# A change to a kernel

A Trainium2 kernel in raw Bass. Each change is traced through the code before it is run; then its result is given, and at the end why.

## The inputs

From the reference program:

~~~python
kernel_name = 'mk_hybrid_d1_jaxref_r8_20dd0f'
~~~

The reference program's inputs, by name, type and shape:

~~~text
L0_attn_a_x: float32 [16, 256, 128]
L0_attn_a_Wq: float32 [128, 128]
L0_attn_a_bq: float32 [128]
L0_attn_a_Wk: float32 [128, 128]
L0_attn_a_bk: float32 [128]
L0_attn_a_Wv: float32 [128, 128]
L0_attn_a_bv: float32 [128]
L0_attn_a_Wo: float32 [128, 128]
L0_attn_a_bo: float32 [128]
L0_attn_b_c_attn_w: float32 [128, 384]
L0_attn_b_c_attn_b: float32 [384]
L0_attn_b_c_proj_w: float32 [128, 128]
L0_attn_b_c_proj_b: float32 [128]
L0_ffn_gate_w: float32 [64, 128]
L0_ffn_gate_bias: float32 [64]
L0_ffn_Wg: float32 [64, 88, 128]
L0_ffn_Wu: float32 [64, 88, 128]
L0_ffn_Wd: float32 [64, 128, 88]
L0_ffn_Sg: float32 [176, 128]
L0_ffn_Su: float32 [176, 128]
L0_ffn_Sd: float32 [128, 176]
~~~

## The kernel

This version passes the check below. Parts that the changes do not touch are left out, as marked.

~~~python
from contextlib import ExitStack
import numpy as np
import concourse.bass as bass
from concourse import mybir
F32 = mybir.dt.float32
F32R = mybir.dt.float32r
F16 = mybir.dt.float16
BF16 = mybir.dt.bfloat16
I32 = mybir.dt.int32
ACT = mybir.ActivationFunctionType
ALU = mybir.AluOpType
AX = mybir.AxisListType
P = 128
D = 128
# ... lines 15 to 19 left out
HEADS, HD = 16, 8
QUADS = HEADS // 4
EXPERTS, INNER = 64, 88
# ... lines 23 to 30 left out
NSUBS = TOKENS // P
PAIRS = NSUBS // 2
# ... lines 33 to 40 left out
MTILES = 368
# ... lines 42 to 50 left out
XS, WS, HS, TS = 64.0, 16.0, 16.0, 64.0
# ... lines 52 to 57 left out
def moe_constants(pool, g, made, iota, steps, part):
# ... lines 59 to 67 left out
    if part in (1, 2):
# ... lines 69 to 71 left out
        then(pool.affine_select(out=t, in_=t, compare_op=ALU.is_gt, fill=0.0, base=0, pattern=[[1, EXPERTS]],
                                channel_multiplier=-1))
        then(pool.memset(quadrant(g.same_half, h, h), 1.0))
        for k in range(2):
            t = quadrant(g.same_expert, h, k)
            then(pool.memset(t, 1.0))
            then(pool.affine_select(out=t, in_=t, compare_op=ALU.is_equal, fill=0.0, base=0,
                                    pattern=[[-1, EXPERTS]], channel_multiplier=1))
    if part == 3:
        t = quadrant(g.first_half, 0, 1)
        then(pool.memset(t, 1.0))
        then(pool.affine_select(out=t, in_=t, compare_op=ALU.is_equal, fill=0.0, base=0, pattern=[[-1, EXPERTS]],
                                channel_multiplier=1))
    if part == 4:
        then(pool.memset(g.ones16[:], 1.0))
        then(pool.memset(g.tri16[:], 1.0))
        then(pool.affine_select(out=g.tri16[:], in_=g.tri16[:], compare_op=ALU.is_ge, fill=0.0, base=0,
                                pattern=[[1, P]], channel_multiplier=-1))
        then(pool.affine_select(out=g.tri16[:], in_=g.tri16[:], compare_op=ALU.not_equal, fill=float(FAR), base=0,
                                pattern=[[1, P]], channel_multiplier=-1))
    if part == 5:
        then(pool.iota(iota, pattern=[[1, MTILES]], base=0, channel_multiplier=0))
# ... lines 94 to 106 left out
def layernorm(nc, g, tag, logits, ins=None, masks=False):
    with ExitStack() as ctx:
        def sb(n, s, d=F32): return ctx.enter_context(nc.sbuf_tensor(f"{tag}_{n}", s, d))
        sem = g.sems(tag)
# ... lines 111 to 115 left out
        centred, squared, var_ready, log_ready, rstd_ready, normed, hi_ready, lo_ready = (
            sem(n) for n in ("centred", "squared", "var_ready", "log_ready", "rstd_ready", "normed", "hi_ready", "lo_ready"))
        if logits:
            logits_ready = sem("logits_ready")
        if masks:
            made = sem("made")
        if first:
# ... lines 123 to 125 left out
            loaded, weights_hi, bias_sum, weights_lo = (
                sem(n) for n in ("loaded", "weights_hi", "bias_sum", "weights_lo"))
            LOADS = 6 + 2 * QUADS * 4
            flow_hi, flow_lo, flow_bias = sem("flow_hi"), sem("flow_lo"), sem("flow_bias")
# ... lines 130 to 145 left out
        def _(pe):
# ... lines 147 to 171 left out
            if first:
                pe.wait_ge(loaded, 16 * LOADS)
                pe.matmul(g.bank[5][:, 0:1], g.wo_b[:], bv[:], start=True, stop=True).then_inc(bias_sum, 1)
        @block.scalar
        def _(act):
            act.preload_act_table_set("natural_log_exp_and_others")
            if first:
                act.activation(w16[:, 0, :], g.wqkv_a[:], ACT.Copy, scale=WS).then_inc(flow_hi, 1)
            for n in range(NTILES + 2):
# ... lines 181 to 185 left out
                if 1 <= n <= NTILES:
# ... lines 187 to 194 left out
                    act.activation(rstd[:, m % 2, :], log[:, m % 2, :], ACT.Exp, scale=-0.5).then_inc(rstd_ready, 1)
                if first and n == 3:
                    act.activation(g.bias_hi[:], g.bias[:], ACT.Copy)
                    act.activation(bias16[:], g.bias[:], ACT.Copy).then_inc(flow_bias, 1)
                if first and n == 6:
# ... lines 200 to 202 left out
                    act.activation(g.w16[:, 0, 2, :], wv[:], ACT.Copy, scale=WS).then_inc(weights_hi, 1)
# ... lines 204 to 206 left out
        def _(dve):
            if first:
                dve.wait_ge(flow_hi, 1)
                dve.scalar_tensor_tensor(w16[:, 1, :], g.wqkv_a[:], WS, w16[:, 0, :], ALU.mult, ALU.subtract).then_inc(flow_lo, 1)
# ... lines 211 to 234 left out
            if first:
                dve.wait_ge(bias_sum, 1)
                dve.tensor_tensor(g.bo_sum[:], g.bank[5][:, 0:1], g.bo_b[:], ALU.add).then_inc(weights_lo, 1)
        @block.gpsimd
        def _(pool):
# ... lines 240 to 244 left out
            for m in range(NTILES):
                if masks and m == 0:
# ... lines 247 to 249 left out
                    then(pool.affine_select(out=edge, in_=edge, compare_op=ALU.is_ge, fill=NEG, base=0,
                                            pattern=[[0, 2], [-1, P]], channel_multiplier=1))
                pool.wait_ge(normed, m + 1)
                pool.tensor_scalar(g.xh[:, m * TILE:(m + 1) * TILE], xn[:, m % 3, :], XS, None, ALU.mult).then_inc(hi_ready, 1)
def routing(nc, g, tag):
    with ExitStack() as ctx:
        def sb(n, s, d=F32): return ctx.enter_context(nc.sbuf_tensor(f"{tag}_{n}", s, d))
        sem = g.sems(tag)
        N = NSUBS * EXPERTS
# ... lines 259 to 275 left out
        (scored, chain, turned, copied, picked_ready, ranked, counted, runs_ready, before_ready, start_ready, place_ready,
         gate_up, silu_done, up_copied, h_ready, down_done, added) = (
             sem(n) for n in ("scored", "chain", "turned", "copied", "picked_ready", "ranked", "counted", "runs_ready",
# ... lines 279 to 287 left out
        def _(act):
            for k in range(4):
                act.activation(scores[:, k * 512:(k + 1) * 512], g.bank[4 + k], ACT.Sigmoid,
                               scale=1.0 / (XS * WS)).then_inc(scored, 1)
            def turned_rows(k):
                act.wait_ge(turned, k + 1)
                act.activation(g.xw[:, 4 * k:4 * k + 4, :].rearrange("p b c -> p (b c)"), g.bank[k % 2].bitcast(F16),
                               ACT.Copy).then_inc(copied, 1)
            def taken(u):
# ... lines 297 to 299 left out
                act.activation(silu[u % 3][:], ps_gate[u % 2][0:INNER, :], ACT.Silu, scale=1.0 / (XS * WS)).then_inc(silu_done, 1)
                if u >= 3:
                    act.wait_ge(h_ready, u - 2)
                act.activation(up[u % 3][:], ps_up[u % 2][0:INNER, :], ACT.Copy, scale=1.0 / (XS * WS)).then_inc(up_copied, 1)
# ... lines 304 to 322 left out
        def _(dve):
# ... lines 324 to 383 left out
            for half, cols in enumerate((FIRST, SECOND)):
# ... lines 385 to 395 left out
                dve.tensor_scalar(picked[:, cols], work[:, cols], NEG / 2, None, ALU.is_lt).then_inc(picked_ready, 1)
# ... lines 397 to 416 left out
        def _(pe):
# ... lines 418 to 426 left out
            def gate(u):
# ... lines 428 to 431 left out
                for ps, a, free in ((ps_gate[u % 2], 0, silu_done), (ps_up[u % 2], 2 * INNER, up_copied)):
                    if u >= 2:
                        pe.wait_ge(free, u - 1)
                    w_hi, w_lo = g.sgu[:, c, a:a + INNER], g.sgu[:, c, a + INNER:a + 2 * INNER]
# ... lines 436 to 479 left out
def dispatch(nc, g, tag):
    with ExitStack() as ctx:
        def sb(n, s, d=F32): return ctx.enter_context(nc.sbuf_tensor(f"{tag}_{n}", s, d))
        sem = g.sems(tag)
        N = NSUBS * EXPERTS
        scores, picked, runs, before, ends = g.scores, g.picked, g.runs, g.before, g.ends
# ... lines 486 to 489 left out
        halves = sb("halves", [P, 2, PAIRS, P], F16)
        upto, base, delta, block64 = (sb(n, [P, PAIRS]) for n in ("upto", "base", "delta", "block64"))
        summed = sb("summed", [P, 3, PAIRS])
        both, first, used = (summed[:, k, :] for k in range(3))
# ... lines 494 to 506 left out
        (offsets_ready, pick_ready, rows_ready, sent_act, padded, chain, tiles_ready,
         owner_ready, parts_ready, passed_ready, table_parts, table_copied, seen_ready,
         latest_made, latest_ready, origin_ready, masked, total_ready, weighed, hi_ready, lo_ready, wT_ready, wT_copied,
         spot_ready, looked, compared, product_ready, sent_dve, bounds_ready) = (
             sem(n) for n in ("offsets_ready", "pick_ready", "rows_ready", "sent_act", "padded", "chain",
# ... lines 512 to 515 left out
        written = [sem(f"written{k}") for k in range(SLOTS)]
# ... lines 517 to 645 left out
        def _(act):
            def weights_taken(r):
# ... lines 648 to 651 left out
                act.activation((g.w_hi, g.w_lo)[h][:, 8 * u:8 * u + 8, :].rearrange("p q t -> p (q t)"), ps_wT, ACT.Copy).then_inc(wT_copied, 1)
            for k in range(K):
# ... lines 654 to 659 left out
                act.activation(sent[:, c, :], ps_rows[k % 2], ACT.Copy).then_inc(sent_act, 1)
                if k == 40:
                    act.wait_ge(weighed, 1)
                    act.activation(hi, scores[:], ACT.Copy).then_inc(hi_ready, 1)
# ... lines 664 to 667 left out
        def _(pool):
            pool.iota(spot_i[:], pattern=[[TILE_RUNS * P, CHUNKS], [1, TILE_RUNS]], base=0, channel_multiplier=TILE_RUNS).then_inc(spot_ready, 1)
# ... lines 670 to 683 left out
            pool.tensor_tensor(w3, w3, total[:].unsqueeze(2).to_broadcast([P, NSUBS, EXPERTS]), ALU.mult).then_inc(weighed, 1)
            shape = [P, TILE_RUNS, NSUBS]
            for k in range(CHUNKS):
                pool.wait_ge(compared, k + 1)
                pool.tensor_tensor(seen[:], seen[:], table[:, k, 1, :].unsqueeze(1).to_broadcast(shape), ALU.mult).then_inc(seen_ready, 1)
# ... lines 689 to 691 left out
        def _(dve):
# ... lines 693 to 700 left out
            def choose(b):
# ... lines 702 to 704 left out
                dve.tensor_tensor(pick[:, b % 4, :, 0:LOCAL], ps_z[b % 2].unsqueeze(1).to_broadcast([P, RUN, LOCAL]),
                                  nth4[:].unsqueeze(2).to_broadcast([P, RUN, LOCAL]), ALU.is_equal).then_inc(pick_ready, 1)
# ... lines 707 to 712 left out
            def aside(b):
                if b == 0:
                    dve.wait_ge(product_ready, SMALL_PRODUCT)
                    link(dve.tensor_copy(summed[:], ps_summed))
                    link(dve.tensor_tensor_scan(upto[:], g.ones[:, 0:PAIRS], both, 0.0, ALU.mult, ALU.add))
# ... lines 718 to 720 left out
                elif b == 1:
                    link(dve.tensor_tensor(base[:], upto[:], both, ALU.subtract))
                    link(dve.tensor_tensor(base[:], first, base[:], ALU.add))
                    link(dve.tensor_tensor(over[:], g.local_run[:, 4:5].to_broadcast([P, PAIRS]), used, ALU.is_ge))
                    link(dve.tensor_scalar(over[:], over[:], 65536.0, g.local_run[:, 4:5], ALU.mult, ALU.add))
                elif b == 2:
# ... lines 727 to 730 left out
                    dve.tensor_scalar(passed[:], g.ramp[0:EXPERTS, :], tile1[0:EXPERTS, 0:1], None, ALU.is_ge).then_inc(passed_ready, 1)
                    link(dve.tensor_scalar(ofs[:, 0:MTILES], g.ramp[:], tile0[:, 0:1], None, ALU.is_ge))
                    link(dve.scalar_tensor_tensor(ofs[:, 0:MTILES], g.ramp[:], tile1[:, 0:1], ofs[:, 0:MTILES], ALU.is_lt, ALU.mult))
                elif b == 3:
                    link(dve.tensor_scalar(tile0[:], tile0[:], float(TILE_RUNS), None, ALU.mult))
                    link(dve.tensor_scalar(places[:, 0, :], base[:], tile0[:, 0:1], None, ALU.add))
# ... lines 737 to 770 left out
                elif b == 13:
# ... lines 772 to 775 left out
                    dve.tensor_tensor(g.row[:, :, 0:4], where[:], g.local_run[:, 0:4].unsqueeze(1).to_broadcast([P, PAIRS, 4]), ALU.add)
# ... lines 777 to 783 left out
                if b in (14, 15, 17):
# ... lines 785 to 790 left out
                    dve.tensor_tensor(seen[:], spot[:, k, :].unsqueeze(2).to_broadcast(seen_shape),
                                      table[:, k, 0, :].unsqueeze(1).to_broadcast(seen_shape), ALU.is_ge).then_inc(compared, 1)
# ... lines 793 to 809 left out
            link(dve.memset(ofs[:, MTILES:], 0.0))
# ... lines 811 to 816 left out
def experts(nc, g, tag):
    with ExitStack() as ctx:
        def sb(n, s, d=F32): return ctx.enter_context(nc.sbuf_tensor(f"{tag}_{n}", s, d))
        sem = g.sems(tag)
# ... lines 821 to 826 left out
        ps_T, ps_gate, ps_up, ps_out = ([g.bank[2 * k], g.bank[2 * k + 1]] for k in range(4))
        (turned, xT_ready, gate_done, up_done, silu_done, h_ready, hh_ready, hl_ready, down_done, y_ready) = (
            sem(n) for n in ("turned", "xT_ready", "gate_done", "up_done", "silu_done", "h_ready", "hh_ready",
                             "hl_ready", "down_done", "y_ready"))
        yh_ready = sem("yh_ready")
        loaded = [sem(f"loaded{k}") for k in range(4)]
        stored = [sem(f"stored{k}") for k in range(4)]
# ... lines 834 to 844 left out
        def _(pe):
# ... lines 846 to 870 left out
            for s in range(G + 3):
# ... lines 872 to 884 left out
                if 1 <= s <= G:
                    m_ = s - 1
                    pe.wait_ge(xT_ready, m_ + 1)
                    for ps, k, free, done in ((ps_gate, 0, silu_done, gate_done), (ps_up, 2, h_ready, up_done)):
# ... lines 889 to 894 left out
                        m.then_inc(done, 1)
# ... lines 896 to 916 left out
        def _(act):
            for s in range(G + 2):
                if s < G:
# ... lines 920 to 922 left out
                    act.activation(xT[s % 3][:], ps_T[s % 2].bitcast(F16).rearrange("p (h j r) -> p h r j", h=2, j=RUN),
                                   ACT.Copy).then_inc(xT_ready, 1)
                if 1 <= s <= G:
# ... lines 926 to 929 left out
                    act.activation(h[m % 3][:], ps_gate[m % 2][0:INNER, :], ACT.Silu, scale=1.0 / (XS * WS)).then_inc(silu_done, 1)
                if s >= 2:
# ... lines 932 to 935 left out
                    act.activation(hh[m % 3][:], h[m % 3][:], ACT.Copy).then_inc(hh_ready, 1)
        @block.vector
        def _(dve):
            for s in range(G + 4):
                if 1 <= s <= G:
# ... lines 941 to 943 left out
                    dve.scalar_tensor_tensor(h[m % 3][:], ps_up[m % 2][0:INNER, :], HS / (XS * WS), h[m % 3][:], ALU.mult,
                                             ALU.mult).then_inc(h_ready, 1)
                if s >= 4:
# ... lines 947 to 951 left out
                    dve.tensor_scalar(y[m % 4][:, :, 0, :], out, YS / (WS * HS), None, ALU.mult).then_inc(yh_ready, 1)
                    dve.wait_ge(yh_ready, m + 1)
                    dve.scalar_tensor_tensor(y[m % 4][:, :, 1, :], out, YS / (WS * HS), y[m % 4][:, :, 0, :], ALU.mult,
# ... lines 955 to 974 left out
def combine(nc, g, tag, out_dram):
    with ExitStack() as ctx:
        def sb(n, s, d=F32): return ctx.enter_context(nc.sbuf_tensor(f"{tag}_{n}", s, d))
        sem = g.sems(tag)
# ... lines 979 to 983 left out
        ps_tail = g.bank[0]
        ps_block = [g.psum[:, 512:1280], g.psum[:, 1536:2304]]
        ps_out = [g.bank[5 + k][:, 0:P] for k in range(3)]
        tail_made, block_made, tail_copied, block_copied, tail_back, block_back, tail_summed, summed, added, stored, unit_made = (
            sem(n) for n in ("tail_made", "block_made", "tail_copied", "block_copied", "tail_back", "block_back",
                             "tail_summed", "summed", "added", "stored", "unit_made"))
        tail_read = [sem(f"tail_read{k}") for k in range(2)]
        read = [sem(f"read{k}") for k in range(6)]
# ... lines 992 to 1008 left out
        def _(pe):
            def tables(out, n, b, at, half):
# ... lines 1011 to 1013 left out
                pe.matmul(out[:, n:n + P], own, g.w_hi[half, b // 2, :], start=True, stop=True)
                return pe.matmul(out[:, 2 * n:2 * n + P], own, g.w_lo[half, b // 2, :], start=True, stop=True)
# ... lines 1016 to 1063 left out
        def _(act):
            def copy_block(b):
# ... lines 1066 to 1068 left out
                act.activation(weight[:, b % 2, :, :], ps_block[b % 2].rearrange("p (k t) -> p k t", k=3)[:, 1:3, :],
                               ACT.Copy).then_inc(block_copied, 1)
            def take(b):
                act.wait_ge(summed, b + 1)
                act.activation(g.x_res[:, b * P:(b + 1) * P], ps_out[b % 3], ACT.Copy, scale=1.0 / (TS * YS)).then_inc(added, 1)
            for q in range(PAIRS):
# ... lines 1075 to 1077 left out
                act.activation(weight_t[:], ps_tail[:, P:3 * P].rearrange("p (k t) -> p k t", k=2), ACT.Copy).then_inc(tail_copied, 1)
                copy_block(2 * q)
                if q == 0:
                    act.activation(unit[:], g.ident[:], ACT.Copy, scale=TS * YS).then_inc(unit_made, 1)
# ... lines 1082 to 1089 left out
        def _(dve):
            def select(out, offset, weights, n):
                for j in range(RUN):
                    i = dve.scalar_tensor_tensor(out[:, j, :, :], offset.unsqueeze(1).to_broadcast([P, 2, n]), float(j), weights,
# ... lines 1094 to 1108 left out
                for n in range(NTILES):
                    at = slice(n * TILE, (n + 1) * TILE)
                    sp.wait_ge(added, NSUB * (n + 1))
                    sp.dma_start(out_dram[:, at], g.x_res[:, at]).then_inc(stored, 16)
                sp.wait_ge(stored, 16 * NTILES)
def flow_attention(nc, g, ins, tag):
    with ExitStack() as ctx:
        def sb(n, s, d=F32): return ctx.enter_context(nc.sbuf_tensor(f"{tag}_{n}", s, d))
        sem = g.sems(tag)
        w16, bias16, unit, eps = g.wqkv16, g.bias16, g.unit, g.flow_eps
        early = sb("early", [P, NTILES])
        qk = sb("qk", [P, 2, 4, 2 * D])
        qke = sb("qke", [P, 4, 2 * D])
        dots = [sb(f"dots{k}", [P, 8 * D]) for k in range(2)]
# ... lines 1123 to 1129 stand in the diff
        invn = sb("invn", [P, 4, 2 * HEADS])
        cons = sb("cons", [P, 4, 2 * HEADS])
        cs = sb("cs", [P, 4, HEADS])
        alloc = sb("alloc", [P, 4, HEADS])
        comp = sb("comp", [P, 4, HEADS])
        ps_qk = ps_cum = g.psum[:, 0:1024]
# ... lines 1136 to 1145 stand in the diff
        PER = EXPERTS // NTILES
        COLS = PER * INNER
        w_stage = [sb("wg_stage", [P, COLS]), sb("wu_stage", [P, COLS])]
# ... lines 1149 to 1156 stand in the diff
        def cols(s):
            t, b = s // 2, s % 2
            return slice(b * SEQ + t * P, b * SEQ + (t + 1) * P)
        @block.sync
        def _(sp):
            sp.dma_start(s_stage[:, 0, :], ins["wg"][:, ROUTED:]).then_inc(s_loaded, 16)
            sp.dma_start(s_stage[:, 1, :], ins["wu"][:, ROUTED:]).then_inc(s_loaded, 16)
            sp.dma_start(g.sd[:], ins["wd"][ROUTED:, :].rearrange("(e p) d -> p e d", p=INNER)).then_inc(s_loaded, 16)
            for i in range(N):
                if i >= 1:
                    sp.wait_ge(w_lo, 3 * i)
                sp.dma_start(w_stage[0][:], ins["wg"][:, i * COLS:(i + 1) * COLS]).then_inc(w_loaded, 16)
                sp.dma_start(w_stage[1][:], ins["wu"][:, i * COLS:(i + 1) * COLS]).then_inc(w_loaded, 16)
                sp.dma_start(d_stage[:], ins["wd"][i * COLS:(i + 1) * COLS, :].rearrange("(e p) d -> p e d", p=INNER)).then_inc(w_loaded, 16)
            sp.wait_ge(cleared, 1)
            for k in range(PAIRS):
                rows = slice(DUMP + k * P, DUMP + (k + 1) * P)
                sp.dma_start(g.y_table[rows, :], zero[:]).then_inc(zeroed, 16)
            sp.wait_ge(zeroed, 16 * PAIRS)
        @block.tensor
        def _(pe):
            def running(out, src):
                pe.matmul(out[0], g.tri[:], src[0], start=True, stop=True)
                pe.matmul(out[1], g.tri[:], src[1], start=True, stop=False)
                return pe.matmul(out[1], g.ones[:], src[0], start=False, stop=True)
            def project(i):
# ... lines 1183 to 1188 stand in the diff
                        pe.matmul(out, g.xh[:, at], w16[:, 0, w0:w1], start=True, stop=False)
                        pe.matmul(out, g.xh[:, at], w16[:, 1, w0:w1], start=False, stop=False)
                        pe.matmul(out, g.xl[:, at], w16[:, 0, w0:w1], start=False, stop=False)
                        m = pe.matmul(out, unit[:], bias16[:, w0:w1], start=False, stop=True)
                m.then_inc(qkv_ready, 1)
            def cumulate(i):
                pe.wait_ge(qk_ready, i + 1)
# ... lines 1196 to 1212 stand in the diff
                j, done = i - 1, i - 2
                if 0 <= j < N:
                    key_values(j, 0)
                if done >= 0:
                    pe.wait_ge(o_ready, 4 * done + 4)
# ... lines 1218 to 1235 stand in the diff
                    project(i + 1)
                if i < N:
                    pe.wait_ge(cs_ready, i + 1)
                    if done >= 0:
                        pe.wait_ge(added, done + 1)
                    running([ps_cs[:, 0:32], ps_cs[:, 32:64]], [cs[:, 2 * t:2 * t + 2, :] for t in range(2)]).then_inc(ccum_ready, 1)
                if 0 <= j < N:
                    key_values(j, 3)
                if i + 1 < N:
                    cumulate(i + 1)
        @block.scalar
        def _(act):
            def take(i):
# ... lines 1249 to 1254 stand in the diff
                for a, b in ((0, D), (D, 0)):
                    m = act.activation(qke[:, :, a:a + D], qk[:, i % 2, :, b:b + D], ACT.Identity, bias=eps[:, 0:1])
# ... lines 1257 to 1264 stand in the diff
            for i in range(N + 2):
                done = i - 2
                if done >= 0:
                    act.wait_ge(oT_ready, done + 1)
                    if done >= 1:
                        act.wait_ge(proj_ready, done)
# ... lines 1271 to 1276 stand in the diff
                    act.activation(cs[:], cons[:, :, 0:HEADS], ACT.Exp).then_inc(cs_ready, 1)
                    if i >= 1:
                        act.wait_ge(qs_ready, i)
                    act.activation(alloc[:], cons[:, :, HEADS:2 * HEADS], ACT.Sigmoid).then_inc(alloc_ready, 1)
                    if i + 1 < N:
                        take(i + 1)
# ... lines 1283 to 1290 stand in the diff
        @block.vector
        def _(dve):
            steps = [0]
            def link(ins):
                steps[0] += 1
                ins.then_inc(chain, 1)
                dve.wait_ge(chain, steps[0])
            def by_head(ap):
                return ap.rearrange("p (n d) -> p n d", d=HD)
            def over_head(small):
                return small.unsqueeze(3).to_broadcast([P, 4, HEADS, HD])
            def heads(ap):
                return ap.rearrange("p s (h d) -> p s h d", d=HD)
            def mix(j, s):
                n = 4 * j + s
                if s == 0:
                    dve.wait_ge(qs_ready, j + 1)
                    if j >= 2:
                        dve.wait_ge(oT_ready, j - 1)
                dve.wait_ge(kvcum_ready, n + 1)
                if n >= 1:
                    dve.wait_ge(o_ready, n)
                q4 = qs[:, j % 2, s, :].rearrange("p (h d) -> p h d", d=HD).unsqueeze(2).to_broadcast([P, HEADS, HD, HD])
                dve.tensor_tensor(dots[1][:].rearrange("p (h m d) -> p h m d", m=HD, d=HD),
                                  ps_kv[s % 2].rearrange("p (h m d) -> p h m d", m=HD, d=HD), q4, ALU.mult).then_inc(mixed, 1)
                dve.wait_ge(mixed, n + 1)
                dve.tensor_reduce(o[:, j % 2, s, :], by_head(dots[1][:]), AX.X, ALU.add).then_inc(o_ready, 1)
            for i in range(N + 2):
# ... lines 1319 to 1325 stand in the diff
                                             ALU.add, ALU.mult).then_inc(dots_ready, 1)
                    dve.wait_ge(dots_ready, 2 * i + 1)
                    if i >= 1:
                        dve.wait_ge(alloc_scaled, i)
                    flat = inv[:].rearrange("p s h -> p (s h)")
# ... lines 1331 to 1349 stand in the diff
                    if i >= 1:
                        dve.wait_ge(cs_ready, i)
                        dve.wait_ge(alloc_ready, i)
                    link(dve.tensor_reduce(cons[:].rearrange("p s h -> p (s h)"), by_head(dots[0][:]), AX.X, ALU.add))
                    dve.tensor_tensor(cons[:], cons[:], g.inv_normal[:], ALU.mult).then_inc(cons_ready, 1)
                if 0 <= j < N:
                    mix(j, 1)
                    mix(j, 2)
                if i < N:
                    dve.wait_ge(ccum_ready, i + 1)
                    dve.wait_ge(cs_ready, i + 1)
                    if i >= 1:
                        dve.wait_ge(vs_ready, i)
                    flat_comp = comp[:].rearrange("p s h -> p (s h)")
                    link(dve.reciprocal(flat_comp, ps_cs))
                    link(dve.tensor_tensor(flat_comp, flat_comp, cs[:].rearrange("p s h -> p (s h)"), ALU.mult))
                    dve.tensor_tensor(comp[:], comp[:], g.normal[:, :, 0:HEADS], ALU.mult).then_inc(comp_ready, 1)
                    dve.wait_ge(alloc_ready, i + 1)
                    dve.tensor_tensor(alloc[:], alloc[:], inv[:, :, HEADS:2 * HEADS], ALU.mult).then_inc(alloc_scaled, 1)
                if 0 <= j < N:
                    mix(j, 3)
# ... lines 1371 to 1377 stand in the diff
            def heads(ap):
                return ap.rearrange("p s (h d) -> p s h d", d=HD)
            def over_head(small):
                return small.unsqueeze(3).to_broadcast([P, 4, HEADS, HD])
            for i in range(N):
                pool.wait_ge(comp_ready, i + 1)
                pool.wait_ge(v_copied, i + 1)
                vi = v[:, i % 2, :, :]
                pool.tensor_tensor(heads(vi), heads(vi), over_head(comp[:]), ALU.mult).then_inc(vs_ready, 1)
                pool.wait_ge(vs_ready, i + 1)
                for s in range(4):
                    n = 4 * i + s
                    if s == 2:
# ... lines 1391 to 1412 stand in the diff
                pool.tensor_tensor(g.wd[1][:, i * PER:(i + 1) * PER, :], d_stage[:],
                                   g.wd[0][:, i * PER:(i + 1) * PER, :], ALU.subtract).then_inc(w_lo, 1)
KEYS = 64.0
AREA = 3 * P
def softmax_attention(nc, g, tag):
    with ExitStack() as ctx:
        def sb(n, s, d=F32): return ctx.enter_context(nc.sbuf_tensor(f"{tag}_{n}", s, d))
        sem = g.sems(tag)
        q_st, k_st = sb("q_st", [P, 4, QUADS, SEQ], F16), sb("k_st", [P, 4, QUADS, SEQ], F16)
        plain = sb("plain", [P, 2, TILE])
        parts = sb("parts", [P, 2, 3, TILE], F16)
        fixed = sb("fixed", [P, 2, TILE], F16)
        vv = sb("vv", [P, 2, 4, HEADS, 32])
        prob = [sb(f"prob{k}", [P, 4, AREA]) for k in range(3)]
        neg = sb("neg", [P, 2, 3, HEADS])
        maxrows = sb("maxrows", [P, 2, 2, QUADS, P], F16)
        avT = sb("avT", [P, 2, 4, SEQ])
        inv = sb("inv", [P, HEADS])
# ... lines 1431 to 1433 left out
        ps_av = g.bank[6]
        ps_x = g.bank[7]
        (s_ready, m_ready, link, mrow_ready, mT_ready, q_ready, sT_ready, p_ready, masked, av_ready, av_copied, turned,
         inverted, o_ready, oT_ready, oT_copied, proj_ready, added, qk_raw, qk_plain, split, v_raw, v_ready, cleared) = (
             sem(n) for n in ("s_ready", "m_ready", "link", "mrow_ready", "mT_ready", "q_ready", "sT_ready", "p_ready",
                              "masked", "av_ready", "av_copied", "turned", "inverted", "o_ready", "oT_ready", "oT_copied",
                              "proj_ready", "added", "qk_raw", "qk_plain", "split", "v_raw", "v_ready", "cleared"))
        fixed_stored, split_hi = sem("fixed_stored"), sem("split_hi")
        stored = [sem(f"stored{k}") for k in range(2)]
        loaded = [sem(f"loaded{k}") for k in range(4)]
# ... lines 1444 to 1493 left out
        def _(sp):
            sp.wait_ge(cleared, 3)
            def rows_of(parity, k, r):
                return g.qk_dram[parity, k].rearrange("h (i r d) t -> r (h i) d t", r=4, d=HD)[r]
# ... lines 1498 to 1524 left out
        def _(pool):
            pool.memset(maxrows[:], 0.0).then_inc(cleared, 1)
            pool.memset(fixed[:, 0, :], 0.0).then_inc(cleared, 1)
            pool.memset(fixed[:, 1, :], KEYS).then_inc(cleared, 1)
            pool.memset(vv[:, :, :, :, HD:], 0.0).then_inc(cleared, 1)
            pool.wait_ge(cleared, 4)
            pool.memset(vv[:, :, :, :, HD], 1.0).then_inc(cleared, 1)
            def halves(n, k):
# ... lines 1533 to 1540 left out
            for k in range(2):
                halves(0, k)
            for k in range(SLOTS):
                u = k - 8
                if 0 <= u < UNITS:
                    pool.wait_ge(p_ready, 2 * u + 2)
                    for c in range(0, 3, 2):
                        blk = prob[u % 3][:, :, c * P:(c + 1) * P]
                        m = pool.affine_select(out=blk, in_=blk, compare_op=ALU.is_ge, fill=0.0, base=0,
                                               pattern=[[0, 4], [1, P]], channel_multiplier=-1)
                    m.then_inc(masked, 1)
                for half in range(2):
                    job = plan(k, half)
                    if job and job[0] == "raw":
                        halves(job[1], job[2])
        @block.tensor
        def _(pe):
# ... lines 1558 to 1566 left out
            def work(job):
# ... lines 1568 to 1584 left out
                elif kind == "turn":
                    pe.wait_ge(av_copied, 2 * n + 2)
                    for q in range(4):
                        m = pe.transpose(ps_x[:, q * P:(q + 1) * P], avT[:, n % 2, q, span(job[2])], g.ident[:])
                    m.then_inc(turned, 1)
                elif kind == "turn_o":
                    pe.wait_ge(o_ready, 2 * n + 2)
                    for t in range(2):
                        m = pe.transpose(ps_x[:, span(t)], o[:, n % 2, t, :], g.ident[:])
                    m.then_inc(oT_ready, 1)
# ... lines 1595 to 1658 left out
        def _(act):
            act.wait_ge(cleared, 5)
            def work(job):
                kind, n = job[0], job[1]
                if kind == "raw":
# ... lines 1664 to 1666 left out
                    act.activation(plain[:, job[2], :], ps_x, ACT.Identity, bias=g.bqk[:, job[2]:job[2] + 1],
                                   scale=1.0 / (XS * WS)).then_inc(qk_plain, 1)
                elif kind == "value":
# ... lines 1670 to 1672 left out
                    act.activation(vv[:, n % 2, :, :, 0:HD], ps_x.rearrange("p (s h d) -> p s h d", s=4, d=HD), ACT.Copy,
                                   scale=1.0 / (XS * WS)).then_inc(v_ready, 1)
                elif kind == "turn_o":
                    act.wait_ge(oT_ready, n + 1)
                    if n >= 1:
                        act.wait_ge(proj_ready, n)
                    act.activation(oT[:], ps_x[:, 0:SEQ], ACT.Copy).then_inc(oT_copied, 1)
            for k in range(2):
                work(("raw", 0, k))
            for k in range(SLOTS):
                for half in range(2):
                    u = k - 8
                    if 0 <= u < UNITS:
# ... lines 1686 to 1688 left out
                        act.activation(prob[u % 3][:, 2 * (1 - half):2 * (1 - half) + 2, :], banks(("second", 2 * u + half))[:, :, 0:AREA],
                                       ACT.Exp, scale=SCALE).then_inc(p_ready, 1)
                    u = k - 10
                    if half == 1 and 0 <= u < UNITS and u % 2 == 1:
# ... lines 1693 to 1696 left out
                        act.activation(avT[:, b % 2, h - 1:h + 1, :].rearrange("p h t -> p (h t)"), ps_av, ACT.Copy).then_inc(av_copied, 1)
# ... lines 1698 to 1701 left out
        def _(dve):
# ... lines 1703 to 1707 left out
            def work(job):
# ... lines 1709 to 1713 left out
                elif kind == "turn":
                    t = job[2]
                    dve.wait_ge(turned, 2 * n + t + 1)
                    if n >= 2:
                        dve.wait_ge(oT_ready, n - 1)
# ... lines 1719 to 1721 left out
                    dve.reciprocal(inv[:], av[:, :, HD]).then_inc(inverted, 1)
                    dve.wait_ge(inverted, 2 * n + t + 1)
                    dve.tensor_tensor(
                        o[:, n % 2, t, :].rearrange("p (n d) -> p n d", d=HD), av[:, :, 0:HD],
                        inv[:].unsqueeze(2).to_broadcast([P, HEADS, HD]), ALU.mult).then_inc(o_ready, 1)
# ... lines 1727 to 1730 left out
            dve.wait_ge(cleared, 1)
# ... lines 1732 to 1753 left out
def setup(nc, g, ins, tag, first):
    with ExitStack() as ctx:
        sem = g.sems(tag)
        loaded, made, inverted = sem("loaded"), sem("made"), sem("inverted")
        iota = ctx.enter_context(nc.sbuf_tensor(f"{tag}_iota", [P, 4 * 2 * HEADS], I32))
        normal_step, loads = [], []
        gate_hi, gate_lo = sem("gate_hi"), sem("gate_lo")
        cleared, bias_loaded = sem("cleared"), sem("bias_loaded")
        block = ctx.enter_context(nc.Block())
        @block.sync
        def _(sp):
# ... lines 1765 to 1771 left out
            sp.wait_ge(cleared, 1)
# ... lines 1773 to 1778 left out
        def _(pool):
# ... lines 1780 to 1784 left out
            pool.memset(g.bias[:], 0.0).then_inc(cleared, 1)
            then(pool.memset(g.ones[:], 1.0))
# ... lines 1787 to 1789 left out
            then(pool.affine_select(out=g.ident[:], in_=g.ident_f[:], compare_op=ALU.is_equal, fill=0.0, base=0,
                                    pattern=[[-1, P]], channel_multiplier=1))
            then(pool.affine_select(out=g.tri[:], in_=g.ident_f[:], compare_op=ALU.is_ge, fill=0.0, base=0,
                                    pattern=[[1, P]], channel_multiplier=-1))
            then(pool.tensor_copy(g.ident16[:], g.ident[:]))
            then(pool.tensor_tensor(g.centre[:], g.ident[:], g.ones_d[:], ALU.subtract))
            then(pool.iota(iota[:], pattern=[[P, 2], [0, 4 * HEADS]], base=1, channel_multiplier=1))
            then(pool.tensor_copy(g.normal[:].rearrange("p s h -> p (s h)"), iota[:]))
            normal_step.append(k[0])
            then(pool.memset(g.unit[:], XS * WS))
            then(pool.memset(g.flow_eps[:], FLOW_EPS))
        @block.vector
        def _(dve):
# ... lines 1803 to 1805 left out
            dve.scalar_tensor_tensor(g.gate16[:, 1, :], g.gate_wT[:], WS, g.gate16[:, 0, :], ALU.mult, ALU.subtract).then_inc(gate_lo, 1)
        @block.scalar
        def _(act):
            act.wait_ge(loaded, 16 * loads[0])
            act.activation(g.gate16[:, 0, :], g.gate_wT[:], ACT.Copy, scale=WS).then_inc(gate_hi, 1)
def build(nc, ins, outT):
    with ExitStack() as ctx:
# ... lines 1813 to 1815 left out
        def sems(tag):
            def sem(n):
                g.held.append(nc.alloc_semaphore(name=f"{tag}_{n}"))
                return g.held[-1]
            return sem
        g.sems = sems
        def sb(n, s, d=F32): return ctx.enter_context(nc.sbuf_tensor(n, s, d))
        g.psum = ctx.enter_context(nc.psum_tensor("psum", [P, 8 * 512], F32))
        g.bank = [g.psum[:, k * 512:(k + 1) * 512] for k in range(8)]
# ... lines 1825 to 1828 left out
        g.ones, g.ones_d, g.ident, g.ident16, g.ln_eps = sb("ones", [P, P]), sb("ones_d", [P, P]), sb("ident", [P, P]), sb("ident16", [P, P], F16), sb("ln_eps", [P, 1])
        g.earlier, g.same_expert, g.first_half, g.same_half = (sb(n, [P, P]) for n in ("earlier", "same_expert", "first_half", "same_half"))
        g.centre, g.gate16 = sb("centre", [P, P]), sb("gate16", [P, 2, EXPERTS], F16)
        g.ones16, g.tri16 = sb("ones16", [P, P], F16), sb("tri16", [P, P], F16)
        g.ramp, g.minus4 = sb("ramp", [P, MTILES], F16), sb("minus4", [P, LOCAL_PAD], F16)
# ... lines 1834 to 1840 left out
        def constants(c2, tag):
            def sc(n, s, d=F32): return c2.enter_context(nc.sbuf_tensor(f"{tag}_{n}", s, d))
            g.wqkv_a, g.wo_a, g.bo_a = sc("wqkv_a", [P, 3 * D]), sc("wo_a", [P, D]), sc("bo_a", [P, 1])
            g.tri, g.ident_f = sc("tri", [P, P]), sc("ident_f", [P, P])
# ... lines 1845 to 1847 left out
            g.normal, g.inv_normal = sc("normal", [P, 4, 2 * HEADS]), sc("inv_normal", [P, 4, 2 * HEADS])
# ... lines 1849 to 1934 left out
~~~

## The check

Each version is built for the chip and then run in the instruction-level simulator with its race detector on. The run must end, and the outputs must be finite and agree with the reference within bounds. A version can fail by a data race, a semaphore race, a deadlock, NaN or inf, wrong values, a read of memory that it has not written, or a refusal by the build. The simulator fills memory that was never written with NaN and refuses most reads of bytes that still belong to an earlier tile.

## Change 1, to the kernel above

~~~diff
--- before.py
+++ after.py
@@ -1123,7 +1123,7 @@
         flow = sb("flow", [P, 4, 2 * D])
         v = sb("v", [P, 2, 4, D])
         qs = sb("qs", [P, 2, 4, D])
-        kv = sb("kv", [P, 6, HEADS * HD * HD])
+        kv = sb("kv", [P, 5, HEADS * HD * HD])
         o = sb("o", [P, 2, 4, D])
         oT = sb("oT", [P, TILE])
         inv = sb("inv", [P, 4, 2 * HEADS])
@@ -1136,10 +1136,10 @@
         ps_v, ps_cs = g.bank[2], g.bank[7][:, 0:4 * HEADS]
         ps_kv = [g.psum[:, 1536:2560], g.psum[:, 2560:3584]]
         ps_oT = ps_proj = g.bank[7]
-        (qkv_ready, qk_ready, qke_ready, v_copied, cum_ready, dots_ready, flow_ready, fcum_ready, cons_ready, cs_ready,
+        (qkv_ready, qk_ready, qke_ready, v_copied, cum_ready, dots_ready, flow_ready, cons_ready, cs_ready,
          alloc_ready, alloc_scaled, ccum_ready, comp_ready, vs_ready, qs_ready, kv_ready, kvcum_ready, mixed, o_ready, oT_ready, oT_copied,
          proj_ready, added, chain, made) = (sem(n) for n in (
-             "qkv_ready", "qk_ready", "qke_ready", "v_copied", "cum_ready", "dots_ready", "flow_ready", "fcum_ready",
+             "qkv_ready", "qk_ready", "qke_ready", "v_copied", "cum_ready", "dots_ready", "flow_ready",
              "cons_ready", "cs_ready", "alloc_ready", "alloc_scaled", "ccum_ready", "comp_ready", "vs_ready", "qs_ready", "kv_ready",
              "kvcum_ready", "mixed", "o_ready", "oT_ready", "oT_copied", "proj_ready", "added", "chain", "made"))
         N = NTILES
@@ -1149,8 +1149,13 @@
         d_stage = sb("wd_stage", [INNER, PER, D])
         s_stage = sb("s_stage", [P, 2, SHARED])
         zero = sb("zero", [P, RUN * 2 * D], F16)
-        w_loaded, w_scaled, w_hi, w_lo, s_loaded, s_scaled, s_hi, zeroed, cleared = (
-            sem(n) for n in ("w_loaded", "w_scaled", "w_hi", "w_lo", "s_loaded", "s_scaled", "s_hi", "zeroed", "cleared"))
+        w_loaded, w_hi, w_lo, s_loaded, s_hi, zeroed, cleared = (
+            sem(n) for n in ("w_loaded", "w_hi", "w_lo", "s_loaded", "s_hi", "zeroed", "cleared"))
+        same_head = sb("same_head", [P, D])
+        state = sb("state", [P, 2, 2, D])
+        qT = sb("qT", [P, 2, 2, P])
+        ps_state, ps_qT = g.bank[2][:, 0:2 * D], g.bank[2][:, 2 * D:2 * D + 2 * P]
+        states_ready, state_masked, qT_copied = (sem(n) for n in ("states_ready", "state_masked", "qT_copied"))
         block = ctx.enter_context(nc.Block())
         def by_expert(ap):
             return ap.rearrange("p (e c) -> p e c", c=INNER)
@@ -1183,6 +1188,9 @@
                 if i >= 1:
                     pe.wait_ge(dots_ready, 2 * i)
                     pe.wait_ge(v_copied, i)
+                if i >= 2:
+                    pe.wait_ge(state_masked, i - 1)
+                    pe.wait_ge(qT_copied, i - 1)
                 for s in range(4):
                     at = slice(i * TILE + cols(s).start, i * TILE + cols(s).stop)
                     for out, w0, w1 in ((ps_qk[:, s * 256:(s + 1) * 256], 0, 256), (ps_v[:, s * P:(s + 1) * P], 256, 384)):
@@ -1196,17 +1204,25 @@
                 halves = [qk[:, i % 2, 2 * t:2 * t + 2, :] for t in range(2)]
                 running([ps_cum[:, 0:512], ps_cum[:, 512:1024]], halves).then_inc(cum_ready, 1)
             def key_values(j, s):
-                n, t, b = 4 * j + s, s // 2, s % 2
+                n = 4 * j + s
                 pe.wait_ge(kv_ready, n + 1)
                 if n >= 2:
                     pe.wait_ge(mixed, n - 1)
                 for c in range(2):
                     at = slice(c * 512, (c + 1) * 512)
                     out = ps_kv[s % 2][:, at]
-                    m = pe.matmul(out, g.tri[:], kv[:, n % 6, at], start=True, stop=(t == 0))
-                    if t == 1:
-                        m = pe.matmul(out, g.ones[:], kv[:, (n - 2) % 6, at], start=False, stop=True)
+                    m = pe.matmul(out, g.tri[:], kv[:, n % 5, at], start=True, stop=True)
                 m.then_inc(kvcum_ready, 1)
+            def states(j):
+                pe.wait_ge(v_copied, min(j + 2, N))
+                pe.wait_ge(vs_ready, j + 1)
+                for b in range(2):
+                    m = pe.matmul(ps_state[:, b * D:(b + 1) * D], qk[:, j % 2, b, D:2 * D], v[:, j % 2, b, :], start=True, stop=True)
+                m.then_inc(states_ready, 1)
+                pe.wait_ge(qs_ready, j + 1)
+                for b in range(2):
+                    m = pe.transpose(ps_qT[:, b * P:(b + 1) * P], qs[:, j % 2, 2 + b, :], g.ident[:])
+                m.then_inc(states_ready, 1)
             project(0)
             cumulate(0)
             for i in range(N + 2):
@@ -1218,18 +1234,24 @@
                     pe.wait_ge(comp_ready, min(i, N))
                     if done >= 1:
                         pe.wait_ge(added, done)
-                    for s in range(4):
-                        m = pe.transpose(ps_oT[:, cols(s)], o[:, done % 2, s, :], g.ident[:])
+                    for s in range(2):
+                        pe.transpose(ps_oT[:, cols(s)], o[:, done % 2, s, :], g.ident[:])
+                    pe.wait_ge(state_masked, done + 1)
+                    pe.wait_ge(qT_copied, done + 1)
+                    for b in range(2):
+                        pe.matmul(ps_oT[:, cols(2 + b)], state[:, done % 2, b, :], qT[:, done % 2, b, :], start=True, stop=False)
+                        m = pe.matmul(ps_oT[:, cols(2 + b)], o[:, done % 2, 2 + b, :], g.ident[:], start=False, stop=True)
                     m.then_inc(oT_ready, 1)
                 if 0 <= j < N:
                     key_values(j, 1)
+                    states(j)
                 if done >= 0:
                     pe.wait_ge(oT_copied, done + 1)
                     pe.matmul(ps_proj, g.wo_a[:], oT[:], start=True, stop=True).then_inc(proj_ready, 1)
                 if i < N:
                     pe.wait_ge(flow_ready, i + 1)
                     halves = [flow[:, 2 * t:2 * t + 2, :] for t in range(2)]
-                    running([ps_cum[:, 0:512], ps_cum[:, 512:1024]], halves).then_inc(fcum_ready, 1)
+                    running([ps_cum[:, 0:512], ps_cum[:, 512:1024]], halves).then_inc(cum_ready, 1)
                 if 0 <= j < N:
                     key_values(j, 2)
                 if i + 1 < N:
@@ -1249,6 +1271,7 @@
                 act.wait_ge(qkv_ready, i + 1)
                 if i >= 2:
                     act.wait_ge(kv_ready, 4 * (i - 1))
+                    act.wait_ge(states_ready, 2 * (i - 1))
                 act.activation(qk[:, i % 2, :, :].rearrange("p s d -> p (s d)"), ps_qk, ACT.Sigmoid, scale=1.0 / (XS * WS)).then_inc(qk_ready, 1)
                 act.activation(v[:, i % 2, :, :].rearrange("p s d -> p (s d)"), ps_v, ACT.Copy, scale=1.0 / (XS * WS)).then_inc(v_copied, 1)
                 act.wait_ge(qk_ready, i + 1)
@@ -1257,8 +1280,8 @@
                 m.then_inc(qke_ready, 1)
             take(0)
             act.wait_ge(s_loaded, 48)
-            act.activation(s_stage[:], s_stage[:], ACT.Copy, scale=WS).then_inc(s_scaled, 1)
-            act.wait_ge(s_scaled, 1)
+            act.activation(s_stage[:], s_stage[:], ACT.Copy, scale=WS).then_inc(s_hi, 1)
+            act.wait_ge(s_hi, 1)
             for k in range(2):
                 m = act.activation(g.sgu[:, :, 2 * k * INNER:(2 * k + 1) * INNER], by_expert(s_stage[:, k, :]), ACT.Copy)
             m.then_inc(s_hi, 1)
@@ -1271,6 +1294,13 @@
                     act.activation(oT[:], ps_oT, ACT.Copy).then_inc(oT_copied, 1)
                 if i < N:
                     act.activation(early[:, i:i + 1], eps[:], ACT.Exp)
+                j = i - 1
+                if 0 <= j < N:
+                    act.wait_ge(state_masked, j + 1)
+                    if j >= 2:
+                        act.wait_ge(oT_ready, j - 1)
+                    act.activation(qT[:, j % 2, :, :].rearrange("p b t -> p (b t)"), ps_qT, ACT.Copy).then_inc(qT_copied, 1)
+                if i < N:
                     act.wait_ge(cons_ready, i + 1)
                     if i >= 1:
                         act.wait_ge(comp_ready, i)
@@ -1283,8 +1313,8 @@
                     act.wait_ge(w_loaded, 48 * i + 48)
                     act.activation(w_stage[0][:], w_stage[0][:], ACT.Copy, scale=WS)
                     act.activation(w_stage[1][:], w_stage[1][:], ACT.Copy, scale=WS)
-                    act.activation(d_stage[:], d_stage[:], ACT.Copy, scale=WS).then_inc(w_scaled, 1)
-                    act.wait_ge(w_scaled, i + 1)
+                    act.activation(d_stage[:], d_stage[:], ACT.Copy, scale=WS).then_inc(w_hi, 1)
+                    act.wait_ge(w_hi, 2 * i + 1)
                     for k in range(2):
                         act.activation(g.gu[2 * k][:, i * PER:(i + 1) * PER, :], by_expert(w_stage[k][:]), ACT.Copy)
                     act.activation(g.wd[0][:, i * PER:(i + 1) * PER, :], d_stage[:], ACT.Copy).then_inc(w_hi, 1)
@@ -1319,7 +1349,7 @@
                 j, done = i - 1, i - 2
                 if i < N:
                     dve.wait_ge(qke_ready, i + 1)
-                    dve.wait_ge(cum_ready, i + 1)
+                    dve.wait_ge(cum_ready, 2 * i + 1)
                     if i >= 1:
                         dve.wait_ge(cons_ready, i)
                     dve.scalar_tensor_tensor(dots[0][:], ps_cum, FLOW_EPS, qke[:].rearrange("p s d -> p (s d)"),
@@ -1331,19 +1361,24 @@
                     link(dve.tensor_reduce(flat, by_head(dots[0][:]), AX.X, ALU.add))
                     link(dve.reciprocal(flat, flat))
                     if i >= 1:
-                        dve.wait_ge(fcum_ready, i)
+                        dve.wait_ge(cum_ready, 2 * i)
                     link(dve.tensor_tensor(invn[:], inv[:], g.normal[:], ALU.mult))
                     dve.tensor_tensor(heads(flow[:, :, 0:D]), heads(qk[:, i % 2, :, 0:D]), over_head(invn[:, :, HEADS:2 * HEADS]), ALU.mult)
                     dve.tensor_tensor(heads(flow[:, :, D:2 * D]), heads(qk[:, i % 2, :, D:2 * D]), over_head(invn[:, :, 0:HEADS]),
                                       ALU.mult).then_inc(flow_ready, 1)
                 if 0 <= j < N:
                     mix(j, 0)
+                    dve.wait_ge(states_ready, 2 * j + 2)
+                    if j == 0:
+                        dve.wait_ge(cleared, 4)
+                    dve.tensor_tensor(state[:, j % 2, :, :], ps_state.rearrange("p (b d) -> p b d", d=D),
+                                      same_head[:].unsqueeze(1).to_broadcast([P, 2, D]), ALU.mult).then_inc(state_masked, 1)
                 if done >= 0:
                     dve.wait_ge(proj_ready, done + 1)
                     x = g.x_res[:, done * TILE:(done + 1) * TILE]
                     dve.scalar_tensor_tensor(x, ps_proj, g.bo_a[:, 0:1], x, ALU.add, ALU.add).then_inc(added, 1)
                 if i < N:
-                    dve.wait_ge(fcum_ready, i + 1)
+                    dve.wait_ge(cum_ready, 2 * i + 2)
                     dve.scalar_tensor_tensor(dots[0][:], ps_cum, FLOW_EPS, qke[:].rearrange("p s d -> p (s d)"),
                                              ALU.add, ALU.mult).then_inc(dots_ready, 1)
                     dve.wait_ge(dots_ready, 2 * i + 2)
@@ -1371,7 +1406,15 @@
         @block.gpsimd
         def _(pool):
             pool.memset(zero[:], 0.0).then_inc(cleared, 1)
-            iota = kv[:, 5, 0:MTILES].bitcast(I32)
+            pool.memset(same_head[:], 1.0).then_inc(cleared, 1)
+            by_head_cols = same_head[:].rearrange("p (h d) -> p h d", d=HD)
+            pool.wait_ge(cleared, 2)
+            pool.affine_select(out=by_head_cols, in_=by_head_cols, compare_op=ALU.is_ge, fill=0.0, base=0,
+                               pattern=[[-HD, HEADS], [0, HD]], channel_multiplier=1).then_inc(cleared, 1)
+            pool.wait_ge(cleared, 3)
+            pool.affine_select(out=by_head_cols, in_=by_head_cols, compare_op=ALU.is_ge, fill=0.0, base=HD - 1,
+                               pattern=[[HD, HEADS], [0, HD]], channel_multiplier=-1).then_inc(cleared, 1)
+            iota = kv[:, 4, 0:MTILES].bitcast(I32)
             steps = [0]
             for part in range(8):
                 moe_constants(pool, g, made, iota, steps, part)
@@ -1391,22 +1434,22 @@
                         pool.wait_ge(alloc_scaled, i + 1)
                         if i >= 2:
                             pool.wait_ge(mixed, 4 * (i - 1))
+                            pool.wait_ge(states_ready, 2 * (i - 1))
                         pool.tensor_tensor(heads(qs[:, i % 2, :, :]), heads(qk[:, i % 2, :, 0:D]), over_head(alloc[:]), ALU.mult).then_inc(qs_ready, 1)
-                    if n >= 6:
-                        last_reader = n - 6 + (2 if (n - 6) % 4 < 2 else 0)
-                        pool.wait_ge(kvcum_ready, last_reader + 1)
+                    if n >= 5:
+                        pool.wait_ge(kvcum_ready, n - 4)
                     v4 = v[:, i % 2, s, :].rearrange("p (h m) -> p h m", m=HD).unsqueeze(3).to_broadcast([P, HEADS, HD, HD])
                     k4 = qk[:, i % 2, s, D:2 * D].rearrange("p (h d) -> p h d", d=HD).unsqueeze(2).to_broadcast([P, HEADS, HD, HD])
-                    pool.tensor_tensor(kv[:, n % 6, :].rearrange("p (h m d) -> p h m d", m=HD, d=HD), v4, k4, ALU.mult).then_inc(kv_ready, 1)
+                    pool.tensor_tensor(kv[:, n % 5, :].rearrange("p (h m d) -> p h m d", m=HD, d=HD), v4, k4, ALU.mult).then_inc(kv_ready, 1)
                 if i == 0:
-                    pool.wait_ge(s_hi, 1)
+                    pool.wait_ge(s_hi, 2)
                     for k in range(2):
                         a = 2 * k * INNER
                         pool.tensor_tensor(g.sgu[:, :, a + INNER:a + 2 * INNER], by_expert(s_stage[:, k, :]),
                                            g.sgu[:, :, a:a + INNER], ALU.subtract)
                 if i + 1 < N:
                     pool.wait_ge(flow_ready, i + 2)
-                pool.wait_ge(w_hi, i + 1)
+                pool.wait_ge(w_hi, 2 * i + 2)
                 for k in range(2):
                     pool.tensor_tensor(g.gu[2 * k + 1][:, i * PER:(i + 1) * PER, :], by_expert(w_stage[k][:]),
                                        g.gu[2 * k][:, i * PER:(i + 1) * PER, :], ALU.subtract).then_inc(w_lo, 1)
~~~

### Trace

1. Hunks in order.
   - `kv` goes from 6 to 5 slots of 4096 B.
   - `fcum_ready` is dropped.
   - `w_scaled` and `s_scaled` are dropped. `states_ready`, `state_masked` and `qT_copied` are added, with `same_head`, `state` and `qT`. `ps_state` and `ps_qT` are the two halves of bank 2, which is also `ps_v`.
   - `project` gains two waits for `i >= 2`.
   - `key_values` drops the second matmul, and `states(j)` is new.
   - The oT step uses transposes for s=0,1 and matmul pairs for s=2,3 in bank 7. Flow sums now increment `cum_ready`.
   - ACT: `take` gains a wait, the scale steps increment `s_hi` and `w_hi`, and a qT copy is added.
   - DVE: renumbered `cum_ready` waits and the state mask.
   - Pool: mask constants, iota in slot 4, a qs wait, slot waits modulo 5, and new `s_hi`/`w_hi` counts.

2. Space and semaphores. `kv` frees 4096 B. Added are 512 + 2048 + 2048 = 4608 B, so growth is 512 B per partition. The full total cannot be formed from the printed lines. Three semaphores leave and three arrive, so the count is unchanged.

3. Is the arithmetic the same? Slots s=0,1 are the first 128 tokens of sequences b=0,1, and s=2,3 are the second. The old code added `g.ones` times `kv` of slot n-2 to slots 2 and 3. The new matmul takes lhsT k[token, hd] and rhs v[token, hm], giving out[hd, hm] = sum k·v over the first half. The DVE keeps entries with equal heads. The oT matmul is `state`.T @ `qT`, that is, sum over hd of state[hd, hm]·q[hd, t], landing at [hm, t]. `o`.T @ ident adds the local part. `cols(2 + b)` is b*SEQ+P, which matches state b. v is the scaled one (`vs_ready, j + 1`) and q is `qs`, as in `mix`. The values agree up to rounding in fp32.

4. The mask. The first select keeps p - 8h >= 0, the second keeps 7 - p + 8h >= 0. Together p lies in 8h..8h+7. The pattern [[.,16],[0,8]] fits the view [P,16,8]. Each in-place step waits for the one before (`cleared` 2, then 3), and the DVE waits for 4 before its first read. `sp.wait_ge(cleared, 1)` is met by the memset of `zero`, first in Pool's queue and incremented first.

5. PSUM flags. In bank 2 each state matmul and transpose is a closed group, so clearing bits harms nothing. In bank 7, b=0 has start then accumulate, closed before b=1 starts. The Trainium skill's PSUM page says first_mm clears bits but not data, so the transposed columns 0 and 1 survive and b=0's finished sum survives. Output columns are 128 each, inside one bank.

6. Bank 2 timeline. `project(1)` runs in trip 0 with no state before it. In trip i=1, `states(0)` waits `v_copied` >= 2, which is take(1), so ACT has finished reading tile 1's v. It writes both halves, and `states_ready` becomes 2. The DVE waits 2 and reads `ps_state`. ACT waits `state_masked` >= 1 before reading `ps_qT`, so it neither collides with the DVE in the bank nor misses the transposes. `project(2)` later in trip 1 waits `state_masked` >= 1 and `qT_copied` >= 1. For middle i, project(i+1) waits i = j+1 on both. At the last state, min(j+2,N)=N is reachable and no project follows.

7. Reuse of SBUF slots. take(i) overwrites `qk` and `v` slot i%2, last read by states(i-2), and waits `states_ready` 2(i-1), which covers it. `qs` has the same bound in Pool. `state[j%2]` was last read by the oT step of j-2, and `mix(j,0)` has waited `oT_ready, j - 1` just before the mask. ACT waits the same before writing `qT`. The `o` reads sit before the increment of `oT_ready` too.

8. `kv` with 5 slots. Slot n%5 was last read by key_values of n-5 alone, since the second matmul is gone. Its completion count is n-4: n=5 waits 1, n=11 waits 7. The iota area in slot 4 is first overwritten at n=4 by the same Pool engine, after all constant parts. The lines deciding whether the last iota read is chained are left out in part. Part 5's iota goes through `then`, and the many waits by Pool before n=4 (`comp_ready` 2, `vs_ready`) come after.

9. Renumbered counts. `cum_ready` gets cumulate(0)=1, flow 0=2, cumulate(1)=3, flow 1=4. DVE waits 2i+1, then 2i for the previous flow, then 2i+2: 1, 2 in trip 0, and 3, 2, 4 in trip 1. Both increments come from TensorE, whose matmuls complete in program order by the skill's TensorE page. `w_hi` rises by 2 a trip: ACT waits 2i+1, then Pool waits 2i+2. `s_hi`: scale gives 1, ACT waits 1, the last copy gives 2, Pool waits 2. `w_lo` stays 3 per trip for SP.

10. Could the new waits form a cycle? Take trip i=2, j=1, done=0.
    - PE: `key_values(1,0)`, then `o_ready` 4 (mix(0,3), DVE trip 1), `comp_ready` 2 (DVE trip 1), `state_masked` 1 and `qT_copied` 1 (trip 1). oT is then signalled.
    - PE: `key_values(1,1)` needs `mixed` 4, from DVE trip 1. `states(1)` needs `v_copied` 3, from take(2) in ACT trip 1, which waits `states_ready` 2 and `kv_ready` 4, both earlier.
    - `vs_ready` 2 and `qs_ready` 2 are Pool trip 1. Its qs needs `alloc_scaled` 2, DVE trip 1, and its earlier s=1 (n=5) needs only `kvcum_ready` 1. Pool's end of trip 0 needs `flow_ready` 2 and `w_hi` 2, both earlier.
    - DVE trip 2: flow first, mix(1,0), then `states_ready` 4, supplied above.
    - ACT trip 2: `oT_ready` 1, then `state_masked` 2, then `cons_ready` 3, which the DVE gives later, needing from ACT in between only signals already issued, `oT_copied` for `proj_ready` among them.
    - Pool n=7 waits `kvcum_ready` 3, key_values(0,2) in PE trip 1, which needs `mixed` 1 and nothing from n=7.

    No cycle appears.

11. Ends of the loop. Trip i=N: states(N-1) runs, ACT's qT block runs outside `i < N`, DVE masks. Trip N+1: oT for done=N-1 waits `state_masked` N and `qT_copied` N, both reached.

12. Operand rules. The mask multiply has one PSUM tensor and one SBUF tensor, as the PSUM page requires. The transposes are fp32 in and out. Pool touches only SBUF.

13. Weighing. No fault was met. The riskiest new access is bank 2 shared by v, state and qT. Against v it is closed by `pe.wait_ge(v_copied, min(j + 2, N))` on one side and the two waits in `project` on the other. The remaining doubt is 512 B of extra space and the unseen constant lines. The forecast is a pass.

Verdict before the run: it passes the check (chance of passing: 88 in 100).

### Result

The version passed the check. It also gave the right result on a Trainium2 chip.

## Why change 1 passed

A near version failed with a data race:

~~~text
PsumBankConflict: PSUM bank conflict (core 0): DVE READ(psum) and the earlier PE WRITE(psum) both use PSUM bank 2, partitions 0-31, and nothing orders them: the earlier instruction is PE instruction #101 and engine DVE is only synchronized with PE instructions through #99.
Prior Instruction I-538 :  PE Matmult out=[dt.float32@psum_set+1408:[[4096, 128], [1, 128]]] in=[dt.float32@ident_set:[[128, 128], [1, 128]], dt.float32@flow_qs_set+384:[[1024, 128], [1, 128]]] start_tensor_calc=True stop_tensor_calc=True is_transpose=True tile_size=(128, 128) tile_position=(0, 0)  update:S[flow_states_ready]++1
[cut]
~~~

From that version to this one:

~~~diff
--- before.py
+++ after.py
@@ -1293,12 +1293,13 @@
                         act.wait_ge(proj_ready, done)
                     act.activation(oT[:], ps_oT, ACT.Copy).then_inc(oT_copied, 1)
+                if i < N:
+                    act.activation(early[:, i:i + 1], eps[:], ACT.Exp)
                 j = i - 1
                 if 0 <= j < N:
-                    act.wait_ge(states_ready, 2 * (j + 1))
+                    act.wait_ge(state_masked, j + 1)
                     if j >= 2:
                         act.wait_ge(oT_ready, j - 1)
                     act.activation(qT[:, j % 2, :, :].rearrange("p b t -> p (b t)"), ps_qT, ACT.Copy).then_inc(qT_copied, 1)
                 if i < N:
-                    act.activation(early[:, i:i + 1], eps[:], ACT.Exp)
                     act.wait_ge(cons_ready, i + 1)
                     if i >= 1:
@@ -1368,5 +1369,5 @@
                 if 0 <= j < N:
                     mix(j, 0)
-                    dve.wait_ge(states_ready, 2 * j + 1)
+                    dve.wait_ge(states_ready, 2 * j + 2)
                     if j == 0:
                         dve.wait_ge(cleared, 4)
~~~

Bank 2 is the weak place. `ps_v`, `ps_state` and `ps_qT` all lie in it, and PE, DVE and ACT touch it in turn. `states(j)` increments `states_ready` twice, after the two state matmuls and again after the two transposes into `ps_qT`.

The near version's mask waited for `2 * j + 1`, so DVE could read `ps_state` while PE was still transposing into the same bank. The message names this. The PE write starts at element 1408 = 1024 + 256 + 128, the `b=1` half of `ps_qT`, read from `flow_qs` at +384, which is `s=3`. It is PE #101, while DVE is ordered only through #99, likely the last state matmul. The columns are disjoint, but the PSUM page of the Trainium skill sets the hazard by bank and 32-partition quadrant.

`dve.wait_ge(states_ready, 2 * j + 2)` puts both transposes before the DVE read. `act.wait_ge(state_masked, j + 1)` then puts ACT's read after DVE's, which matters because that page counts two reads as a collision too. With only the DVE wait corrected, the two reads would both start from count 2: not run.

At the head of `states(j)`, `pe.wait_ge(v_copied, min(j + 2, N))` waits until ACT's reads of `ps_v` have ended. Afterwards `project` waits for `state_masked` and `qT_copied`. This version also gave the right result on the chip.

The trace in hindsight. The forecast was right. Step 6 decided it: `states_ready` becomes 2, DVE reads, ACT reads after `state_masked`, and `project(2)` waits for both readers. The near run confirms that the second increment is the one that matters. Step 8 rested partly on left-out lines, the last reads of the `iota` area, and step 2 on a total that cannot be formed. The pass settles that the 512 B of growth fit and that the chain of waits in step 10 ends.

To carry over. When one PSUM bank and quadrant is shared by several results and a semaphore is incremented once per producing group, check that each reader on another engine waits for every write into the bank and quadrant that the producer issues without first waiting for that reader, not only the write of its own columns, and that two reading engines are ordered with each other.
